# A change to a kernel

A Trainium2 kernel in Tile for eight cores. Each change is traced through the code before it is run; then its result is given, and at the end why.

## The inputs

From the reference program:

~~~python
kernel_name = 'mk_hybrid_d1_jaxref_r8_0cd0e3'
~~~

The reference program's inputs, by name, type and shape, before any split over the cores:

~~~text
L0_attn_a_x: bfloat16 [4, 512, 128]
L0_attn_a_proj_w: bfloat16 [2, 128, 512]
L0_attn_a_proj_b: bfloat16 [2, 512]
L0_attn_a_reto_w: bfloat16 [2, 128, 128]
L0_attn_a_reto_b: bfloat16 [2, 128]
L0_attn_a_ln1_g: bfloat16 [2, 128]
L0_attn_a_ln1_b: bfloat16 [2, 128]
L0_attn_a_ln2_g: bfloat16 [2, 128]
L0_attn_a_ln2_b: bfloat16 [2, 128]
L0_attn_a_ffn1_w: bfloat16 [2, 128, 512]
L0_attn_a_ffn1_b: bfloat16 [2, 512]
L0_attn_a_ffn2_w: bfloat16 [2, 512, 128]
L0_attn_a_ffn2_b: bfloat16 [2, 128]
L0_attn_a_lnf_g: bfloat16 [128]
L0_attn_a_lnf_b: bfloat16 [128]
L0_attn_b_Wq: bfloat16 [16, 128, 8]
L0_attn_b_Wk: bfloat16 [16, 128, 8]
L0_attn_b_Wv: bfloat16 [16, 128, 8]
L0_attn_b_Wo: bfloat16 [128, 128]
L0_attn_b_bo: bfloat16 [128]
L0_ffn_gate_w: bfloat16 [128, 8]
L0_ffn_w1: bfloat16 [8, 128, 512]
L0_ffn_w3: bfloat16 [8, 128, 512]
L0_ffn_w2: bfloat16 [8, 512, 128]
~~~

## The kernel

This version passes the check below. Lines that stand in the diff are not repeated here, as marked.

~~~python
from contextlib import ExitStack
import numpy as np
import ml_dtypes
from concourse import mybir
import concourse.bass as bass
AF = mybir.ActivationFunctionType
ALU = mybir.AluOpType
AX = mybir.AxisListType
F32 = mybir.dt.float32
BF = mybir.dt.bfloat16
HF = mybir.dt.float16
NEG = -1e30
EPS = 1e-5
def input_shard_spec():
    return {"L0_attn_a_x": (("core_a", "core_b"), None, None)}
def _tables():
    gamma = np.float32(1.0) - np.float32(2.0) ** (-5.0 - np.arange(16, dtype=np.float32))
    g = np.repeat(gamma.astype(np.float64), 8)
    hd = np.arange(128)
    r = np.arange(128)
    var = ((hd[:, None] % 32) // 8 == np.arange(4)[None, :]).astype(np.float64)
    block = (hd[:, None] // 8 == hd[None, :] // 8).astype(np.float64)
# ... lines 23 to 35 stand in the diff
        co = np.stack([one * half, g**256 if half == 0 else one, g**128, one * (1 - half)], 1)
        aug = np.zeros((128, 5))
        aug[9::32, 0] = -60000.0
        aug[10::32, 1] = -60000.0
        aug[8::32, 2:5] = 1.0
        aug[9::32, 3] = 60000.0 * (half == 0)
        aug[10::32, 4] = 60000.0 * (half == 1)
        pf.append(np.concatenate([co, aug], axis=1))
    return cb.astype(ml_dtypes.bfloat16), ch.astype(np.float16), np.stack(pf).astype(np.float32)
def kernel(tc, ins, outs):
    nc = tc.nc
    V, S, T, G, SP = nc.vector, nc.scalar, nc.tensor, nc.gpsimd, nc.sync
    out = outs[0]
    I = {k.replace("L0_attn_a_", "a_").replace("L0_attn_b_", "b_").replace("L0_ffn_", "f_"): v for k, v in ins.items()}
    cb_np, ch_np, pf_np = _tables()
    cb_d, ch_d, pf_d = nc.inline_tensor(cb_np, "cb"), nc.inline_tensor(ch_np, "ch"), nc.inline_tensor(pf_np, "pf")
    pid = nc.partition_id()
    half = pid % 2
    peer = (pid // 2) * 2 + (1 - half)
    groups = [list(range(8))]
    with (
        tc.sbuf_pool(name="const", bufs=1) as cp,
        tc.sbuf_pool(name="work", bufs=2) as wp,
    ):
        P = {}
        def pools(nbig, nsm, nacc):
            es = ExitStack()
            P["big"] = es.enter_context(tc.psum_pool(name="pbig", bufs=nbig))
# ... lines 64 to 69 stand in the diff
        def small(dt=F32, pool="sm"):
            return P[pool].tile([128, 512], dt, name="sm", tag=pool)
        def smallb():
# ... lines 73 to 79 stand in the diff
            return t
# ... lines 81 to 98 stand in the diff
        SP.dma_start(out=rows[:, 0:2, :], in_=I["a_reto_b"][:, :].unsqueeze(0).broadcast_to([128, 2, 128]))
        f1 = cp.tile([128, 2, 512], BF, name="f1")
        SP.dma_start(out=f1[:, 0, :], in_=I["a_ffn1_w"][0])
        fb = cp.tile([128, 2, 4], BF, name="fb")
        SP.dma_start(out=fb[:], in_=I["a_ffn1_b"][:, :].rearrange("l (p c) -> p l c", c=4))
        f2 = cp.tile([128, 2, 4, 128], BF, name="f2")
        SP.dma_start(out=f2[:, 0], in_=I["a_ffn2_w"][0].rearrange("(p c) d -> p c d", c=4))
        SP.dma_start(out=rows[:, 2:4, :], in_=I["a_ffn2_b"][:, :].unsqueeze(0).broadcast_to([128, 2, 128]))
        SP.dma_start(out=pw[:, 1, :], in_=I["a_proj_w"][1])
        SP.dma_start(out=f1[:, 1, :], in_=I["a_ffn1_w"][1])
        SP.dma_start(out=f2[:, 1], in_=I["a_ffn2_w"][1].rearrange("(p c) d -> p c d", c=4))
        SP.dma_start(out=rows[:, 4, :], in_=I["a_lnf_g"][:].unsqueeze(0).broadcast_to([128, 128]))
# ... lines 111 to 116 stand in the diff
        wqkv = cp.tile([128, 3, 16, 8], BF, name="wqkv")
        for k, nm in enumerate(("b_Wq", "b_Wk", "b_Wv")):
# ... lines 119 to 137 stand in the diff
        G.memset(mhalf[:], -0.5)
# ... lines 139 to 146 stand in the diff
            mv = wp.tile([128, n, 2], F32, name="mv" + tag, tag="mv")
            for t in range(n):
                V.bn_stats(st[:, t, :], x[:, t, :])
            for t in range(n):
                V.bn_aggr(mv[:, t, :], st[:, t, :])
            return mv
        def rsqrt(mv, n, tag, mul=None, add=EPS):
            ve = wp.tile([128, n], F32, name="ve" + tag, tag="ve")
            if mul is None:
                V.tensor_scalar(ve[:], mv, add, None, ALU.add)
            else:
                V.tensor_scalar(ve[:], mv, mul, add, ALU.mult, ALU.add)
            rs = wp.tile([128, n], F32, name="rs" + tag, tag="rs")
            G.tensor_tensor(rs[:], ve[:], mhalf[:, 0:n], ALU.pow)
            return rs
        def center(x, mv, rs, n, tag, fine=False):
            xc = wp.tile([128, n, 128], HF, name="xc" + tag, tag="xc%d" % n)
            dg = wp.tile([128, n, 128], HF, name="dg" + tag, tag="dg%d" % n)
            for t in range(n):
                V.tensor_scalar(xc[:, t, :], x[:, t, :], mv[:, t, 0:1], None, ALU.subtract)
            if fine:
                xl = wp.tile([128, n, 128], HF, name="xl" + tag, tag="xl%d" % n)
                for t in range(n):
                    V.scalar_tensor_tensor(xl[:, t, :], x[:, t, :], mv[:, t, 0:1], xc[:, t, :], ALU.subtract, ALU.subtract)
            p = small()
            for t in range(n):
                V.tensor_scalar(dg[:, t, :], ident, rs[:, t:t + 1], None, ALU.mult)
                T.matmul(p[:, t * 128:(t + 1) * 128], lhsT=xc[:, t, :], rhs=dg[:, t, :], start=True, stop=not fine)
                if fine:
                    T.matmul(p[:, t * 128:(t + 1) * 128], lhsT=xl[:, t, :], rhs=dg[:, t, :], start=False, stop=True)
            return p
        def ln_T(x, n, tag, fine=False):
            mv = stats(x, n, tag)
            return center(x, mv, rsqrt(mv[:, :, 1], n, tag), n, tag, fine)
        xr = cp.tile([128, 2, 128], F32, name="xr")
        ubuf = cp.tile([128, 2, 128], HF, name="ubuf")
        uall = cp.tile([128, 8, 256], HF, name="uall")
        def retention(l):
            nt = 4 if l == 0 else 2
# ... lines 186 to 303 stand in the diff
                inter(sR[:, 1], 2, 1)
# ... lines 305 to 310 stand in the diff
                inter(rB[:, 0], 2, 1)
                inter(rB[:, 1], 3, 1, True)
            gd = wp.tile([128, 256], HF, name="gd")
            po = small()
            for t in range(2):
                c = slice(t * 128, (t + 1) * 128)
                V.scalar_tensor_tensor(gd[:, c], ret[:, c], 0.5, gt[:, c], ALU.mult, ALU.mult)
                T.matmul(po[:, c], lhsT=gd[:, c], rhs=rw[:, l, :], start=True, stop=True)
# ... lines 319 to 340 stand in the diff
            V.tensor_tensor(xr[:], pf2[:, 0:256].rearrange("p (t c) -> p t c", t=2), xrb[:], ALU.add)
        with tc.manual_schedule(engines={ET.PE, ET.DVE, ET.Activation}):
# ... lines 343 to 362 stand in the diff
            xT = wp.tile([128, 256], HF, name="xTm")
            V.tensor_copy(xT[:], pt[:, 0:256])
            xTl = wp.tile([128, 256], HF, name="xTl")
            V.tensor_tensor(xTl[:], pt[:, 0:256], xT[:], ALU.subtract)
            pl = small()
            for t in range(2):
                T.matmul(pl[:, t * 8:(t + 1) * 8], lhsT=xT[:, t * 128:(t + 1) * 128], rhs=gwb[:], start=True, stop=False)
                T.matmul(pl[:, t * 8:(t + 1) * 8], lhsT=xTl[:, t * 128:(t + 1) * 128], rhs=gwb[:], start=False, stop=True)
            lg = wp.tile([128, 2, 8], F32, name="lg")
            V.tensor_copy(lg[:], pl[:, 0:16].rearrange("p (t e) -> p t e", t=2))
            mx = wp.tile([128, 2, 8], F32, name="mx")
            for t in range(2):
                V.max(out=mx[:, t, :], in_=lg[:, t, :])
            sm = wp.tile([128, 2], F32, name="smid")
            V.tensor_tensor(sm[:], mx[:, :, 0], mx[:, :, 1], ALU.add)
            df = wp.tile([128, 2, 8], F32, name="df")
            for t in range(2):
                V.tensor_scalar(df[:, t, :], lg[:, t, :], 2.0, sm[:, t:t + 1], ALU.mult, ALU.subtract)
            tg = wp.tile([128, 2, 8], F32, name="tg")
            S.activation(tg[:], df[:], AF.Tanh, scale=0.5)
            ge = wp.tile([128, 2, 8], F32, name="ge")
            for t in range(2):
                V.tensor_scalar(ge[:, t, :], lg[:, t, :], mx[:, t, 1:2], None, ALU.is_ge)
            gate = wp.tile([128, 2, 8], HF, name="gate")
            V.scalar_tensor_tensor(gate[:].rearrange("p t e -> p (t e)"), tg[:].rearrange("p t e -> p (t e)"), 1.0, ge[:].rearrange("p t e -> p (t e)"), ALU.add, ALU.mult)
            xg = wp.tile([128, 8, 256], HF, name="xg")
            acc = small()
            def gates(q):
                pg = big()
                for e4 in range(4):
                    e = 4 * q + e4
                    for t in range(2):
                        T.matmul(pg[:, e4 * 256 + t * 128: e4 * 256 + (t + 1) * 128], lhsT=gate[:, t, e:e + 1].broadcast_to([128, 128]), rhs=ident, start=True, stop=True)
                V.tensor_tensor(xg[:, 4 * q:4 * q + 4, :], pg[:].rearrange("p (e n) -> p e n", e=4), xT[:].unsqueeze(1).broadcast_to([128, 4, 256]), ALU.mult)
            def up(e, w, rhs):
                p = big()
                wv = w[:, e, :].rearrange("p (q c) -> p c q", c=4)
                for c in range(4):
                    T.matmul(p[:, c * 256:(c + 1) * 256], lhsT=wv[:, c, :], rhs=rhs, start=True, stop=True)
                return p
            sil = wp.tile([128, 8, 1024], HF, name="sil", bufs=1)
            hs = wp.tile([128, 8, 4, 256], HF, name="hs", bufs=1)
            def silu(e):
                a = up(e, w1, xT[:])
                S.activation(sil[:, e, :], a[:], AF.Silu)
            def down(e):
                for t in range(2):
                    for c in range(4):
                        T.matmul(acc[:, t * 128:(t + 1) * 128], lhsT=hs[:, e, c, t * 128:(t + 1) * 128], rhs=w2[:, e, c, :], start=(e == 0 and t == 0 and c == 0), stop=(e == 7 and c == 3), skip_group_check=True)
            silu(0)
            silu(1)
            gates(0)
            gates(1)
            for e in range(8):
                b = up(e, w3, xg[:, e, :])
                V.tensor_tensor(hs[:, e].rearrange("p c n -> p (c n)"), b[:], sil[:, e, :], ALU.mult)
                if e + 2 < 8:
                    silu(e + 2)
                if e > 0:
                    down(e - 1)
            down(7)
            xo = cp.tile([128, 2, 128], odt, name="xo" + nm)
# ... lines 425 to 438 stand in the diff
        pt = ln_T(x2, 2, "at")
        x2b = cp.tile([128, 2, 128], F32, name="x2b")
        G.tensor_tensor(x2b[:], x2[:], bo[:].unsqueeze(1).broadcast_to([128, 2, 128]), ALU.add)
        xTo = cp.tile([128, 2, 128], HF, name="xTo")
        V.tensor_copy(xTo[:], pt[:, 0:256].rearrange("p (t n) -> p t n", t=2))
        xall = cp.tile([128, 8, 256], HF, name="xall")
        with tc.collective(replica_groups=groups, shared_outs=[xall[:]], sems=1, stream="x") as cc:
            (recv,) = cc.sems
            n = cc.remote_dma_broadcast_einops(xall[:], xTo[:].rearrange("p t n -> p (t n)"), remote_sem=recv, repeat="R p f -> S p R f")
            cc.wait_inc(recv, n, acquire=[xall[:]])
        es.close()
        es = pools(2, 3, 1)
        xTp = cp.tile([128, 2, 128], HF, name="xTp")
# ... lines 452 to 458 stand in the diff
            p = big()
            for i in range(4):
                T.matmul(p[:, i * 256:(i + 1) * 256], lhsT=wx[:, w, i], rhs=src[:], start=True, stop=True)
            return p[:].rearrange("p (i t n) -> p i t n", i=4, t=2)
# ... lines 463 to 470 stand in the diff
        rc = wp.tile([128, 256], F32, name="rc")
        ao = wp.tile([128, 256], HF, name="ao")
        pTs = {}
        p1t = {}
        def p1mm(g, jp):
            t, il = grp[g]
            nb = 2 + 2 * t
# ... lines 478 to 484 stand in the diff
                    j = 2 * jp + jj
                    o = jj * 512 + ii * W
                    ops.append(lambda o=o, j=j, i=i, ii=ii: T.matmul(ps[:, o:o + W], lhsT=qx[32 * j:32 * j + 32, i, t, :], rhs=kx[32 * j:32 * j + 32, i, 0:nb, :], start=(ii == 0), stop=False, skip_group_check=True))
            def fin():
                for jj in range(2):
                    for ii in range(len(il)):
                        o = jj * 512 + (ii + 1) * W
                        T.matmul(ps[:, o - 256:o - 128], lhsT=identb, rhs=mN, start=False, stop=True, skip_group_check=True)
                V.tensor_reduce(nmx[:, t, il[0]:il[-1] + 1, 64 * jp + 8:64 * jp + 64:32].rearrange("p i j -> p j i"), ps[:].rearrange("p (j i n) -> p j i n", j=2, n=W), AX.X, ALU.max, negate=True)
            return ops, fin
        def q2(g):
            t, il = grp[g]
            pq = p1t[g]
            for ii, i in enumerate(il):
                T.matmul(pq[:, ii * 128:(ii + 1) * 128], lhsT=wx[:, 0, i], rhs=xTo[:, t, :], start=True, stop=False)
                T.matmul(pq[:, ii * 128:(ii + 1) * 128], lhsT=nmx[:, t, i, :], rhs=ident, start=False, stop=True)
            S.activation(qx2[:, il[0]:il[-1] + 1, t, :], pq[:, 0:128 * len(il)].rearrange("p (i n) -> p i n", n=128), AF.Identity, bias=aug(t))
        def p2mm(g, jp):
            t, il = grp[g]
            nb = 2 + 2 * t
            W = nb * 128
            if g not in pTs:
                pTs[g] = wp.tile([128, 4, len(il), W], HF, name="pT%d" % t, tag="pT", bufs=3)
            pT = pTs[g]
            if g >= 4:
                ps = big()
                pss = [ps[:, 0:512], ps[:, 512:1024]]
            else:
                pss = [small() for _ in range(2)]
            ops = []
            for ii, i in enumerate(il):
                for b in range(nb):
                    for jj in range(2):
                        j = 2 * jp + jj
                        o = ii * W + b * 128
                        ops.append(lambda o=o, j=j, i=i, b=b, ii=ii, jj=jj: T.matmul(pss[jj][:, o:o + 128], lhsT=kx[32 * j:32 * j + 32, i, b, :], rhs=qx2[32 * j:32 * j + 32, i, t, :], start=(ii == 0 and b == 0), stop=False, skip_group_check=True))
            def fin():
                for jj in range(2):
                    for ii in range(len(il)):
                        o = (ii + 1) * W
                        T.matmul(pss[jj][:, o - 256:o - 128], lhsT=identb, rhs=mT, start=False, stop=True, skip_group_check=True)
                    if g < 4:
                        S.activation(pT[:, 2 * jp + jj], pss[jj][:].rearrange("p (i n) -> p i n", n=W), AF.Exp, scale=float(1.0 / np.sqrt(8.0)))
                if g >= 4:
                    S.activation(pT[:, 2 * jp:2 * jp + 2], ps[:].rearrange("p (j i n) -> p j i n", j=2, n=W), AF.Exp, scale=float(1.0 / np.sqrt(8.0)))
            return ops, fin
        def both(a, b):
            (o1, f1_), (o2, f2_) = a, b
            n = max(len(o1), len(o2)) // 2
            for k in range(n):
                for o in (o1, o2):
                    for f in o[2 * k:2 * k + 2]:
                        f()
            f2_()
            f1_()
        def one(a):
            for f in a[0]:
                f()
            a[1]()
        def av(g, part):
            t, il = grp[g]
            pT = pTs[g]
            nb = 2 + 2 * t
            order = [b for b in range(nb) if b != nb - 2] + [nb - 2]
# ... lines 549 to 555 stand in the diff
        def norm(t):
            c = slice(t * 128, (t + 1) * 128)
# ... lines 558 to 564 stand in the diff
            S.activation(kx[:, :, 0::2, :], pk, AF.Identity, bias=aug(2))
            V.tensor_copy(xTp[:].rearrange("p t n -> p (t n)"), xall[:, bass.ds(peer, 1), :].rearrange("p o f -> p (o f)"))
            V.tensor_scalar(qx[:, :, 1, :], p[:, :, 1, :], aug(1), None, ALU.add)
            vproj(xTo, 0, V.tensor_copy)
# ... lines 569 to 575 stand in the diff
            one(p1mm(1, 0))
            q2(0)
            one(p1mm(1, 1))
            nd = small(pool="acc")
            for g in range(6):
                if g < 4:
                    both(p2mm(g, 0), p1mm(g + 2, 1))
                else:
                    one(p2mm(g, 0))
                if g < 5:
                    q2(g + 1)
                if g > 0:
                    av(g - 1, 0)
                if g < 4:
                    both(p2mm(g, 1), p1mm(g + 2, 0))
                else:
                    one(p2mm(g, 1))
                if g > 0:
                    av(g - 1, 1)
                if g == 2:
                    norm(0)
            av(5, 0)
            av(5, 1)
            norm(1)
        po = small()
        for t in range(2):
            T.matmul(po[:, t * 128:(t + 1) * 128], lhsT=ao[:, t * 128:(t + 1) * 128], rhs=woT[:], start=True, stop=True)
# ... lines 603 to 609 stand in the diff
            (recv,) = cc.sems
            n = cc.remote_dma_broadcast_einops(oall[:], x4[:].rearrange("p t n -> p (t n)"), remote_sem=recv, repeat="R p f -> S p R f")
            cc.wait_inc(recv, n, acquire=[oall[:]])
        ov = oall[:].rearrange("p (b h) (t d) -> p b h t d", h=2, t=2)
        od = out[:, :, :].rearrange("b (c p) d -> p b c d", p=128)
        for h in range(2):
            SP.dma_start(out=od[:, :, h, :], in_=ov[:, :, h, 0, :])
            S.dma_start(out=od[:, :, 3 - h, :], in_=ov[:, :, h, 1, :])
        es.close()
~~~

## The check

Each version is built for the chip and then run in the instruction-level simulator with its race detector on. The run must end, and the outputs must be finite and agree with the reference within bounds. A version can fail by a data race, a semaphore race, a deadlock, NaN or inf, wrong values, a read of memory that it has not written, or a refusal by the build. The simulator fills memory that was never written with NaN and refuses most reads of bytes that still belong to an earlier tile. Tile gives a tile its slot at its first write; tiles of one tag take their slots in the order in which the code first writes them, while other ready work may be reordered; a deadlock over slots is found when the kernel is built.

## Change 1, to the kernel above

~~~diff
--- before.py
+++ after.py
@@ -23,13 +23,12 @@
     ident = np.eye(128)
     tri = (r[None, :] >= r[:, None]).astype(np.float64)
     onesexp = np.broadcast_to((np.arange(32)[None, :] // 8 == np.arange(4)[:, None]).astype(np.float64).reshape(1, 128), (128, 128))
-    wvmask = np.broadcast_to(var.T.reshape(1, 512), (128, 512))
     causal_n = np.where(r[None, :] <= r[:, None], 0.0, NEG)
-    cb = np.concatenate([ident, tri, block, onesexp, wvmask, causal_n, causal_n.T], axis=1)
+    cb = np.concatenate([onesexp, ident, causal_n, causal_n.T], axis=1)
     tq = g[:, None] ** r[None, :]
     tk = (g[:, None] ** -r[None, :].astype(float))[:, None, :] * var[:, :, None]
     tkl = g[None, :] ** (128.0 - r[:, None])
-    ch = np.concatenate([ident, tq, tk.reshape(128, 512), tkl], axis=1)
+    ch = np.concatenate([ident, tq, tk.reshape(128, 512), tkl, tri, block], axis=1)
     pf = []
     for half in (0, 1):
         one = np.ones(128)
@@ -64,6 +63,8 @@
             P["sm"] = es.enter_context(tc.psum_pool(name="psm", bufs=nsm))
             if nacc:
                 P["acc"] = es.enter_context(tc.psum_pool(name="pacc", bufs=nacc))
+            else:
+                P["fp"] = es.enter_context(tc.psum_pool(name="pfill", bufs=1)).tile([128, 512], F32, name="fillp")
             return es
         def big():
             return P["big"].tile([128, 1024], F32, name="big", tag="big")
@@ -73,7 +74,7 @@
             return small(BF)
         def smallh():
             return small(HF)
-        es = pools(2, 4, 0)
+        es = pools(2, 3, 0)
         def load(shape, dt, src, name, eng=SP):
             t = cp.tile(shape, dt, name=name)
             eng.dma_start(out=t[:], in_=src)
@@ -81,18 +82,19 @@
         S.preload_act_table(AF.Gelu)
         x0 = cp.tile([128, 4, 128], BF, name="x0")
         xd = I["a_x"][0]
-        offs = (half, 1 - half, 3 - half, half + 2)
-        for s in (0, 2, 1, 3):
-            SP.dma_start(out=x0[:, s, :], in_=xd[bass.ds(offs[s] * 128, 128), :])
-        ch = load(list(ch_np.shape), HF, ch_d[:, :], "cht", S)
+        pa = S.partition_id() % 2
+        for eng, s, off in ((SP, 0, half), (SP, 2, 3 - half), (S, 1, 1 - pa), (S, 3, pa + 2)):
+            eng.dma_start(out=x0[:, s, :], in_=xd[bass.ds(off * 128, 128), :])
+        ch = load(list(ch_np.shape), HF, ch_d[:, :], "cht")
         vec = cp.tile([16, 128], BF, name="vec")
-        for k, nm in enumerate(("a_ln1_g", "a_ln1_b", "a_ln2_g", "a_ln2_b")):
-            S.dma_start(out=vec[2 * k:2 * k + 2, :], in_=I[nm][:, :])
+        S.dma_start(out=vec[0:2, :], in_=I["a_ln1_g"][:, :])
+        S.dma_start(out=vec[2:4, :], in_=I["a_ln1_b"][:, :])
         S.dma_start(out=vec[8:16, :], in_=I["a_proj_b"][:, :].rearrange("l (c d) -> (l c) d", c=4))
         pw = cp.tile([128, 2, 512], BF, name="pw")
         SP.dma_start(out=pw[:, 0, :], in_=I["a_proj_w"][0])
         brow = load([1, 2, 512], BF, I["a_proj_b"][:, :].unsqueeze(0), "brow", S)
-        cb = load(list(cb_np.shape), BF, cb_d[:, :], "cbt", S)
+        S.dma_start(out=vec[4:6, :], in_=I["a_ln2_g"][:, :])
+        S.dma_start(out=vec[6:8, :], in_=I["a_ln2_b"][:, :])
         pf = load([128, pf_np.shape[2]], F32, pf_d[bass.ds(half, 1), :, :].rearrange("o p f -> p (o f)"), "pft")
         rw = load([128, 2, 128], BF, I["a_reto_w"][:, :, :].rearrange("l d f -> d l f"), "rw")
         rows = cp.tile([128, 6, 128], BF, name="rows")
@@ -111,6 +113,7 @@
         SP.dma_start(out=rows[:, 5, :], in_=I["a_lnf_b"][:].unsqueeze(0).broadcast_to([128, 128]))
         lnf = rows[:, 4:6, :]
         gwb = load([128, 8], BF, I["f_gate_w"][:, :], "gwb")
+        cb = load(list(cb_np.shape), BF, cb_d[:, :], "cbt")
         w1 = load([128, 8, 512], BF, I["f_w1"][:, :, :].rearrange("e d f -> d e f"), "w1")
         w3 = load([128, 8, 512], BF, I["f_w3"][:, :, :].rearrange("e d f -> d e f"), "w3")
         w2 = load([128, 8, 4, 128], BF, I["f_w2"][:, :, :].rearrange("e (p c) d -> p e c d", c=4), "w2")
@@ -119,19 +122,19 @@
             SP.dma_start(out=wqkv[:, k, :, :], in_=I[nm][:, :, :].rearrange("h d k -> d h k"))
         wo = load([128, 128], BF, I["b_Wo"][:, :], "wo")
         bo = load([128, 128], BF, I["b_bo"][:].unsqueeze(0).broadcast_to([128, 128]), "bo")
-        identb, tri, block = cb[:, 0:128], cb[:, 128:256], cb[:, 256:384]
-        onesexp = cb[:, 384:512].rearrange("p (i c) -> p i c", i=4)
-        wvmask = cb[:, 512:1024].rearrange("p (i c) -> p i c", i=4)
-        mN, mT = cb[:, 1024:1152], cb[:, 1152:1280]
+        onesexp = cb[:, 0:128].rearrange("p (i c) -> p i c", i=4)
+        identb, mN, mT = cb[:, 128:256], cb[:, 256:384], cb[:, 384:512]
         ident, tq = ch[:, 0:128], ch[:, 128:256]
         tk = ch[:, 256:768].rearrange("p (i n) -> p i n", i=4)
-        tkl = ch[:, 768:896]
+        tkl, tri, block = ch[:, 768:896], ch[:, 896:1024], ch[:, 1024:1152]
         co = lambda c: pf[:, c:c + 1]
         aug = lambda c: pf[:, 4 + c:5 + c]
         def fill(n):
-            p = small()
             for _ in range(n):
-                T.matmul(p[:, 0:256], lhsT=identb, rhs=cb[:, 0:256], start=True, stop=True)
+                T.matmul(P["fp"][:, 0:256], lhsT=ident, rhs=ch[:, 0:256], start=True, stop=True)
+        def table(func, dep):
+            tt = wp.tile([128, 1], F32, name="tbl", tag="tbl")
+            S.activation(tt[:], dep, func, scale=0.0)
         ones = cp.tile([1, 128], HF, name="ones")
         G.memset(ones[:], 1.0)
         mhalf = cp.tile([128, 4], F32, name="mhalf")
@@ -139,8 +142,14 @@
         vT = cp.tile([128, 16], F32, name="vT")
         hb = cp.tile([128, 2], F32, name="hb")
         b1 = cp.tile([128, 2, 4], F32, name="b1")
-        wvx = cp.tile([128, 3, 4, 128], BF, name="wvx")
-        bvx = cp.tile([1, 2, 4, 128], BF, name="bvx")
+        vxr = cp.tile([128, 2, 2, 544], HF, name="vxr")
+        G.memset(vxr[:], 0.0)
+        vxa = cp.tile([128, 4, 544], HF, name="vxa")
+        G.memset(vxa[:], 0.0)
+        def diag(v):
+            return v.rearrange("p (i x) -> p i x", x=136)[:, :, 0:128].rearrange("p i (j c) -> p i j c", c=32)[:, :, :, 0:8]
+        def heads(v):
+            return v.rearrange("p (j i d) -> p i j d", i=4, d=8)
         ET = mybir.EngineType
         def stats(x, n, tag):
             st = wp.tile([128, n, 6], F32, name="st" + tag, tag="st")
@@ -186,118 +195,127 @@
             own = [0, 2] if l == 0 else [0, 1]
             if l == 0:
                 mv = stats(x0, 4, "0")
-                pt = center(x0, mv, rsqrt(mv[:, :, 1], 4, "00", 1.0 + EPS, EPS * EPS), 4, "0")
-                vt = smallb()
-                T.transpose(vt[:, 0:16], vec[:], identb[0:16, 0:16])
+                rs00 = rsqrt(mv[:, :, 1], 4, "00", 1.0 + EPS, EPS * EPS)
+                vt = small()
+                T.matmul(vt[:, 0:16], lhsT=vec[:], rhs=ident[0:16, 0:16], start=True, stop=True)
                 V.tensor_copy(vT[:], vt[:, 0:16])
+                V.tensor_scalar(hb[:], vT[:, 8:16].rearrange("p (l c) -> p l c", l=2)[:, :, 3], 0.5, None, ALU.mult)
+                pt = center(x0, mv, rs00, 4, "0")
             else:
+                fill(14)
                 pt = ln_T(xr, 2, "a1")
             xT = wp.tile([128, nt, 128], HF, name="xT%d" % l)
-            V.tensor_scalar(xT[:], pt[:, 0:nt * 128].rearrange("p (t n) -> p t n", t=nt), vT[:, l:l + 1], vT[:, 2 + l:3 + l], ALU.mult, ALU.add)
             if l == 0:
-                V.tensor_scalar(hb[:], vT[:, 8:16].rearrange("p (l c) -> p l c", l=2)[:, :, 3], 0.5, None, ALU.mult)
                 rs = rsqrt(mv[:, 0::2, 1], 2, "01")
+                pv4 = pt[:].rearrange("p (t n) -> p t n", t=4)
+                V.tensor_scalar(xT[:, 0::2, :], pv4[:, 0::2, :], vT[:, l:l + 1], vT[:, 2 + l:3 + l], ALU.mult, ALU.add)
+                S.activation(xT[:, 1::2, :], pv4[:, 1::2, :], AF.Identity, bias=vT[:, 2 + l:3 + l], scale=vT[:, l:l + 1])
+            else:
+                V.tensor_scalar(xT[:, 0, :], pt[:, 0:128], vT[:, l:l + 1], vT[:, 2 + l:3 + l], ALU.mult, ALU.add)
+                S.activation(xT[:, 1, :], pt[:, 128:256], AF.Identity, bias=vT[:, 2 + l:3 + l], scale=vT[:, l:l + 1])
             xo_ap = xT[:, 0::2, :] if l == 0 else xT[:]
             pbias = lambda c: vT[:, 8 + 4 * l + c:9 + 4 * l + c]
             kvs = [0, 1, 3] if l == 0 else [0, 1]
             kn = wp.tile([128, 3, 128], HF, name="kn")
             vn = wp.tile([128, 3, 128], HF, name="vn")
             qk = big()
+            vx = vxr[:, l]
             def kvrow(u, t):
                 pk = small()
                 T.matmul(pk[:, 0:256], lhsT=xT[:, t, :], rhs=pw[:, l, 128:384], start=True, stop=False)
                 T.matmul(pk[:, 0:256], lhsT=ones[:], rhs=brow[:, l, 128:384], start=False, stop=True)
                 V.tensor_tensor(kn[:, u, :], pk[:, 0:128], tkl, ALU.mult)
                 S.copy(vn[:, u, :], pk[:, 128:256])
+                if t in own:
+                    S.copy(diag(vx[:, own.index(t)]), heads(pk[:, 128:256]))
             def states():
                 pu = small()
                 n = len(kvs)
                 for u in range(n):
                     T.matmul(pu[:, u * 128:(u + 1) * 128], lhsT=kn[:, u, :], rhs=vn[:, u, :], start=True, stop=True)
                 return pu
-            if l == 1:
+            T.matmul(qk[:, 512:768], lhsT=pw[:, l, 128:256], rhs=xo_ap, start=True, stop=True)
+            T.matmul(qk[:, 0:256], lhsT=pw[:, l, 0:128], rhs=xo_ap, start=True, stop=True)
+            kx = wp.tile([128, 4, 2, 128], HF, name="kx")
+            qT = wp.tile([128, 2, 128], HF, name="qT")
+            scT = wp.tile([128, 2, 4, 4, 128], HF, name="scT")
+            def kxe(t):
+                V.scalar_tensor_tensor(kx[:, :, t, :], qk[:, 512 + t * 128:640 + t * 128].unsqueeze(1).broadcast_to([128, 4, 128]), pbias(1), tk, ALU.add, ALU.mult)
+            def scores(t):
+                ps = [big(), big()]
+                for i in range(4):
+                    for j in range(4):
+                        T.matmul(ps[j // 2][:, j % 2 * 512 + i * 128: j % 2 * 512 + (i + 1) * 128], lhsT=kx[32 * j:32 * j + 32, i, t, :], rhs=qT[32 * j:32 * j + 32, t, :], start=True, stop=True)
+                d = [scT[:, t, 2 * jp:2 * jp + 2].rearrange("p j i n -> p (j i) n") for jp in range(2)]
+                src = [p[:].rearrange("p (a n) -> p a n", n=128) for p in ps]
+                V.tensor_tensor(d[0], src[0], tri.unsqueeze(1).broadcast_to([128, 8, 128]), ALU.mult)
+                S.copy(d[1], src[1])
+                G.affine_select(out=d[1], in_=d[1], pattern=[[0, 8], [1, 128]], compare_op=ALU.is_ge, fill=0.0, base=0, channel_multiplier=-1)
+            def qeva():
+                V.scalar_tensor_tensor(qT[:], qk[:, 0:256].rearrange("p (t n) -> p t n", t=2), pbias(0), tq.unsqueeze(1).broadcast_to([128, 2, 128]), ALU.add, ALU.mult)
+            qs = wp.tile([128, 4, 128], HF, name="qs")
+            xob = wp.tile([128, 256], HF, name="xob")
+            th = wp.tile([128, 256], HF, name="th")
+            gt = wp.tile([128, 256], HF, name="gt")
+            xrb = wp.tile([128, 2, 128], F32, name="xrb", tag="xrb")
+            def gate():
+                pxo = small()
+                T.matmul(pxo[:, 0:256], lhsT=pw[:, l, 384:512], rhs=xo_ap, start=True, stop=True)
+                S.activation(xob[:], pxo[:, 0:256], AF.Identity, bias=pbias(3))
+                S.activation(th[:], pxo[:, 0:256], AF.Tanh, bias=hb[:, l:l + 1], scale=0.5)
+            def scaled():
+                for c in range(4):
+                    S.activation(qs[:, c, :], qT[:, min(c, 1), :], AF.Copy, scale=co(c))
+            if l == 0:
+                kxe(0)
+                qeva()
+                kvrow(0, 0)
+                kxe(1)
+                scores(0)
+                kvrow(1, 1)
+                kvrow(2, 3)
+                pu = states()
+                sR = wp.tile([128, 3, 128], HF, name="sR")
+                pk2 = small()
+                T.matmul(pk2[:, 0:128], lhsT=xT[:, 2, :], rhs=pw[:, l, 256:384], start=True, stop=False)
+                T.matmul(pk2[:, 0:128], lhsT=ones[:], rhs=brow[:, l, 256:384], start=False, stop=True)
+                S.copy(diag(vx[:, 1]), heads(pk2[:, 0:128]))
+                V.tensor_tensor(sR[:], pu[:, 0:384].rearrange("p (t c) -> p t c", t=3), block.unsqueeze(1).broadcast_to([128, 3, 128]), ALU.mult)
+                scores(1)
+                gate()
+                scaled()
+                for t in range(2):
+                    G.tensor_scalar(xr[:, t, :], x0[:, 2 * t, :], mv[:, 2 * t, 0:1], rs[:, t:t + 1], ALU.subtract, ALU.mult)
+            else:
                 kvrow(0, 0)
                 kvrow(1, 1)
-            T.matmul(qk[:, 512:768], lhsT=pw[:, l, 128:256], rhs=xo_ap, start=True, stop=True)
-            T.matmul(qk[:, 0:256], lhsT=pw[:, l, 0:128], rhs=xo_ap, start=True, stop=True)
-            if l == 1:
+                kxe(0)
+                qeva()
                 pu = states()
-            kx = wp.tile([128, 4, 2, 128], HF, name="kx")
-            qT = wp.tile([128, 2, 128], HF, name="qT")
-            def kxe(t):
-                V.scalar_tensor_tensor(kx[:, :, t, :], qk[:, 512 + t * 128:640 + t * 128].unsqueeze(1).broadcast_to([128, 4, 128]), pbias(1), tk, ALU.add, ALU.mult)
-            kxe(0)
-            V.scalar_tensor_tensor(qT[:], qk[:, 0:256].rearrange("p (t n) -> p t n", t=2), pbias(0), tq.unsqueeze(1).broadcast_to([128, 2, 128]), ALU.add, ALU.mult)
-            if l == 1:
                 V.tensor_tensor(ubuf[:], pu[:, 0:256].rearrange("p (t c) -> p t c", t=2), block.unsqueeze(1).broadcast_to([128, 2, 128]), ALU.mult)
                 with tc.collective(replica_groups=groups, shared_outs=[uall[:]], sems=1, stream="u") as cc:
                     (recv,) = cc.sems
                     n = cc.remote_dma_broadcast_einops(uall[:], ubuf[:].rearrange("p t c -> p (t c)"), remote_sem=recv, repeat="R p f -> S p R f")
                     cc.wait_inc(recv, n, acquire=[uall[:]])
-            kxe(1)
-            qs = wp.tile([128, 4, 128], HF, name="qs")
-            for c in range(4):
-                G.tensor_scalar(qs[:, c, :], qT[:, min(c, 1), :], co(c), None, ALU.mult)
-            vx = wp.tile([128, 2, 4, 128], HF, name="vx")
-            def vxp(t):
-                pv = small()
-                T.matmul(pv[:], lhsT=xT[:, own[t], :], rhs=wvx[:, l], start=True, stop=False)
-                T.matmul(pv[:], lhsT=ones[:], rhs=bvx[:, l], start=False, stop=True)
-                S.copy(vx[:, t], pv[:].rearrange("p (i c) -> p i c", i=4))
-            scT = wp.tile([128, 2, 4, 4, 128], HF, name="scT")
-            def scores(t, jp):
-                ps = big()
-                for i in range(4):
-                    for jj in range(2):
-                        j = 2 * jp + jj
-                        T.matmul(ps[:, jj * 512 + i * 128: jj * 512 + (i + 1) * 128], lhsT=kx[32 * j:32 * j + 32, i, t, :], rhs=qT[32 * j:32 * j + 32, t, :], start=True, stop=True)
-                d = scT[:, t, 2 * jp:2 * jp + 2].rearrange("p j i n -> p (j i) n")
-                src = ps[:].rearrange("p (a n) -> p a n", n=128)
-                if jp == 0:
-                    V.tensor_tensor(d, src, tri.unsqueeze(1).broadcast_to([128, 8, 128]), ALU.mult)
-                else:
-                    S.copy(d, src)
-                    G.affine_select(out=d, in_=d, pattern=[[0, 8], [1, 128]], compare_op=ALU.is_ge, fill=0.0, base=0, channel_multiplier=-1)
-            if l == 0:
-                for q in range(2):
-                    V.tensor_tensor(wvx[:, q], pw[:, q, 256:384].unsqueeze(1).broadcast_to([128, 4, 128]), wvmask, ALU.mult) if q == 0 else None
-                    G.tensor_tensor(bvx[:, q], brow[:, q, 256:384].unsqueeze(1).broadcast_to([1, 4, 128]), wvmask[0:1], ALU.mult)
-            scores(0, 1)
-            scores(0, 0)
-            vxp(0)
-            scores(1, 1)
-            scores(1, 0)
-            pxo = small()
-            T.matmul(pxo[:, 0:256], lhsT=pw[:, l, 384:512], rhs=xo_ap, start=True, stop=True)
-            if l == 0:
-                for u, t in enumerate(kvs):
-                    kvrow(u, t)
-                pu = states()
-                sR = wp.tile([128, 3, 128], HF, name="sR")
-                V.tensor_tensor(sR[:], pu[:, 0:384].rearrange("p (t c) -> p t c", t=3), block.unsqueeze(1).broadcast_to([128, 3, 128]), ALU.mult)
-            vxp(1)
-            xob = wp.tile([128, 256], HF, name="xob")
-            S.activation(xob[:], pxo[:, 0:256], AF.Identity, bias=pbias(3))
-            th = wp.tile([128, 256], HF, name="th")
-            S.activation(th[:], pxo[:, 0:256], AF.Tanh, bias=hb[:, l:l + 1], scale=0.5)
-            if l == 0:
-                for t in range(2):
-                    V.tensor_scalar(xr[:, t, :], x0[:, 2 * t, :], mv[:, 2 * t, 0:1], rs[:, t:t + 1], ALU.subtract, ALU.mult)
-            xrb = wp.tile([128, 2, 128], F32, name="xrb", tag="xrb")
+                scores(0)
+                kxe(1)
+                fill(4)
+                scores(1)
+                gate()
+                scaled()
             G.tensor_tensor(xrb[:], xr[:], rows[:, l:l + 1, :].broadcast_to([128, 2, 128]), ALU.add)
-            gt = wp.tile([128, 256], HF, name="gt")
             V.scalar_tensor_tensor(gt[:], th[:], 1.0, xob[:], ALU.add, ALU.mult)
             ret = small()
-            def av(t, jp):
+            def av(t):
                 for i in range(4):
-                    for j in (2 * jp, 2 * jp + 1):
-                        T.matmul(ret[32 * j:32 * j + 32, t * 128:(t + 1) * 128], lhsT=vx[:, t, i, 32 * j:32 * j + 32], rhs=scT[:, t, j, i, :], start=(t == 0 and i == 0), stop=False, skip_group_check=True, tile_position=(0, 32 * j))
+                    for j in range(4):
+                        T.matmul(ret[32 * j:32 * j + 32, t * 128:(t + 1) * 128], lhsT=vx[:, t, 128 * i + 32 * j:128 * i + 32 * j + 32], rhs=scT[:, t, j, i, :], start=(t == 0 and i == 0), stop=False, skip_group_check=True, tile_position=(0, 32 * j))
             def inter(R, c, t, stop=False):
                 T.matmul(ret[:, t * 128:(t + 1) * 128], lhsT=R, rhs=qs[:, c, :], start=False, stop=stop, skip_group_check=True)
-            av(0, 0)
-            av(0, 1)
-            av(1, 0)
-            av(1, 1)
+            fill(4)
+            av(0)
+            fill(2)
+            av(1)
             if l == 0:
                 inter(sR[:, 1], 0, 0)
                 inter(sR[:, 0], 1, 1)
@@ -305,6 +323,7 @@
                 inter(sR[:, 2], 3, 1, True)
             else:
                 rB = wp.tile([128, 2, 128], HF, name="rB")
+                fill(2)
                 V.tensor_copy(rB[:].rearrange("p t c -> p (t c)"), uall[:, bass.ds(peer, 1), :].rearrange("p o f -> p (o f)"))
                 inter(ubuf[:, 0], 1, 1)
                 inter(rB[:, 0], 0, 0)
@@ -319,22 +338,23 @@
             V.tensor_tensor(xr[:], po[:, 0:256].rearrange("p (t c) -> p t c", t=2), xrb[:], ALU.add)
         def ffn(l):
             xrb = wp.tile([128, 2, 128], F32, name="xrb", tag="xrb")
+            fill(14)
             if l == 0:
                 V.tensor_copy(b1[:], fb[:])
             pt = ln_T(xr, 2, "f%d" % l)
             G.tensor_tensor(xrb[:], xr[:], rows[:, 2 + l:3 + l, :].broadcast_to([128, 2, 128]), ALU.add)
             xT2 = wp.tile([128, 256], HF, name="xT2")
-            V.tensor_scalar(xT2[:], pt[:, 0:256], vT[:, 4 + l:5 + l], vT[:, 6 + l:7 + l], ALU.mult, ALU.add)
-            if l == 0:
-                V.tensor_tensor(wvx[:, 1], pw[:, 1, 256:384].unsqueeze(1).broadcast_to([128, 4, 128]), wvmask, ALU.mult)
+            V.tensor_scalar(xT2[:, 0:128], pt[:, 0:128], vT[:, 4 + l:5 + l], vT[:, 6 + l:7 + l], ALU.mult, ALU.add)
+            S.activation(xT2[:, 128:256], pt[:, 128:256], AF.Identity, bias=vT[:, 6 + l:7 + l], scale=vT[:, 4 + l:5 + l])
             hh = wp.tile([128, 4, 256], HF, name="hh")
             f1v = f1[:, l, :].rearrange("p (q c) -> p c q", c=4)
-            ph = [big(), big()]
+            ph = [big(), big(), small(), small()]
             for c in range(4):
-                d = ph[c % 2][:, (c // 2) * 512:(c // 2) * 512 + 256]
+                d = ph[c][:, 0:256]
                 T.matmul(d, lhsT=f1v[:, c, :], rhs=xT2[:], start=True, stop=True)
                 S.activation(hh[:, c, :], d, AF.Gelu, bias=b1[:, l, c:c + 1])
             pf2 = small()
+            fill(3)
             for c in range(4):
                 for t in range(2):
                     T.matmul(pf2[:, t * 128:(t + 1) * 128], lhsT=hh[:, c, t * 128:(t + 1) * 128], rhs=f2[:, l, c, :], start=(c == 0 and t == 0), stop=(c == 3), skip_group_check=True)
@@ -343,20 +363,19 @@
             for l in range(2):
                 retention(l)
                 ffn(l)
-        def normalize(x, mv, rs, n, dt, tag):
-            xh = wp.tile([128, n, 128], dt, name="xh" + tag, tag="xh" + str(dt))
-            for t in range(n):
-                V.tensor_scalar(xh[:, t, :], x[:, t, :], mv[:, t, 0:1], rs[:, t:t + 1], ALU.subtract, ALU.mult)
-            return xh
         es.close()
-        es = pools(3, 2, 0)
+        es = pools(2, 3, 0)
+        x0b = cp.tile([128, 2, 128], F32, name="x0b")
+        G.tensor_tensor(x0b[:], x0[:, 0::2, :], lnf[:, 1:2, :].broadcast_to([128, 2, 128]), ALU.add)
+        x1 = cp.tile([128, 2, 128], F32, name="x1")
+        fill(14)
         mv = stats(xr, 2, "lf")
         rs = rsqrt(mv[:, :, 1], 2, "lf")
-        xhf = normalize(xr, mv, rs, 2, F32, "lf")
-        x1 = cp.tile([128, 2, 128], F32, name="x1")
-        V.tensor_tensor(xhf[:], xhf[:], lnf[:, 0:1, :].broadcast_to([128, 2, 128]), ALU.mult)
-        V.tensor_tensor(xhf[:], xhf[:], lnf[:, 1:2, :].broadcast_to([128, 2, 128]), ALU.add)
-        V.tensor_tensor(x1[:], xhf[:], x0[:, 0::2, :], ALU.add)
+        xhf = wp.tile([128, 2, 128], F32, name="xhf")
+        for t in range(2):
+            V.scalar_tensor_tensor(xhf[:, t, :], xr[:, t, :], mv[:, t, 0:1], lnf[:, 0, :], ALU.subtract, ALU.mult)
+        for t in range(2):
+            V.scalar_tensor_tensor(x1[:, t, :], xhf[:, t, :], rs[:, t:t + 1], x0b[:, t, :], ALU.mult, ALU.add)
         def moe(x, odt, nm):
             fill(14)
             pt = ln_T(x, 2, nm, True)
@@ -425,14 +444,13 @@
             V.scalar_tensor_tensor(xo[:].rearrange("p t c -> p (t c)"), acc[:, 0:256], 0.5, x[:].rearrange("p t c -> p (t c)"), ALU.mult, ALU.add)
             return xo
         x2 = moe(x1, F32, "m0")
-        V.tensor_tensor(wvx[:, 2], wqkv[:, 2].rearrange("p h k -> p (h k)").unsqueeze(1).broadcast_to([128, 4, 128]), wvmask, ALU.mult)
         wx = cp.tile([128, 2, 4, 128], BF, name="wx")
         G.memset(wx[:], 0.0)
         for k in range(2):
             for i in range(4):
                 G.tensor_copy(wx[:, k, i].rearrange("p (j c) -> p j c", j=4)[:, :, 0:8], wqkv[:, k].rearrange("p (j i) d -> p i j d", i=4)[:, i])
-        pwo = smallb()
-        T.transpose(pwo[:, 0:128], wo[:], identb)
+        pwo = small()
+        T.matmul(pwo[:, 0:128], lhsT=wo[:], rhs=ident, start=True, stop=True)
         woT = cp.tile([128, 128], BF, name="woT")
         V.tensor_copy(woT[:], pwo[:, 0:128])
         fill(14)
@@ -452,7 +470,6 @@
         qx = cp.tile([128, 4, 2, 128], HF, name="qx")
         qx2 = cp.tile([128, 4, 2, 128], HF, name="qx2")
         kx = cp.tile([128, 4, 4, 128], HF, name="kxb")
-        vx = cp.tile([128, 4, 4, 128], HF, name="vxb")
         nmx = cp.tile([128, 2, 4, 128], HF, name="nmx")
         V.memset(nmx[:], 0.0)
         def proj(w, src):
@@ -463,8 +480,8 @@
         def vproj(src, o, cp_):
             for t in range(2):
                 pv = small()
-                T.matmul(pv[:], lhsT=src[:, t, :], rhs=wvx[:, 2], start=True, stop=True)
-                cp_(vx[:, 2 * t + o], pv[:].rearrange("p (i c) -> p i c", i=4))
+                T.matmul(pv[:, 0:128], lhsT=src[:, t, :], rhs=wqkv[:, 2].rearrange("p h k -> p (h k)"), start=True, stop=True)
+                cp_(diag(vxa[:, 2 * t + o]), heads(pv[:, 0:128]))
         nd = None
         first = [True] * 4
         grp = [(0, (0, 1)), (0, (2, 3))] + [(1, (i,)) for i in range(4)]
@@ -478,7 +495,7 @@
             W = nb * 128
             ps = big()
             p1t[g] = ps
-            T.matmul(ps[:, 0:256], lhsT=identb, rhs=cb[:, 0:256], start=True, stop=True, skip_group_check=True)
+            T.matmul(ps[:, 0:256], lhsT=identb, rhs=cb[:, 128:384], start=True, stop=True, skip_group_check=True)
             ops = []
             for ii, i in enumerate(il):
                 for jj in range(2):
@@ -549,7 +566,7 @@
             for b in order[part * nb // 2:(part + 1) * nb // 2]:
                 for ii, i in enumerate(il):
                     for j in range(4):
-                        T.matmul(nd[32 * j:32 * j + 32, t * 128:(t + 1) * 128], lhsT=vx[:, b, i, 32 * j:32 * j + 32], rhs=pT[:, j, ii, b * 128:(b + 1) * 128], start=first[j], stop=False, skip_group_check=True, tile_position=(0, 32 * j))
+                        T.matmul(nd[32 * j:32 * j + 32, t * 128:(t + 1) * 128], lhsT=vxa[:, b, 128 * i + 32 * j:128 * i + 32 * j + 32], rhs=pT[:, j, ii, b * 128:(b + 1) * 128], start=first[j], stop=False, skip_group_check=True, tile_position=(0, 32 * j))
                         first[j] = False
                     for j in range(4):
                         T.matmul(nd[32 * j:32 * j + 32, 256 + t * 128:256 + (t + 1) * 128], lhsT=onesexp[:, i, :], rhs=pT[:, j, ii, b * 128:(b + 1) * 128], start=False, stop=(t == 1 and i == 3 and b == order[-1]), skip_group_check=True, tile_position=(0, 32 * j))
@@ -558,7 +575,7 @@
             V.reciprocal(rc[:, c], nd[:, 256 + t * 128:384 + t * 128])
             V.tensor_tensor(ao[:, c], nd[:, c], rc[:, c], ALU.mult)
         with tc.manual_schedule(engines={ET.PE, ET.DVE, ET.Activation}):
-            S.preload_act_table(AF.Exp)
+            table(AF.Exp, xTo[:, 0, 0:1])
             p = proj(0, xTo)
             V.tensor_scalar(qx[:, :, 0, :], p[:, :, 0, :], aug(0), None, ALU.add)
             pk = proj(1, xTo)
@@ -569,7 +586,6 @@
             p = proj(1, xTp)
             S.activation(kx[:, :, 1, :], p[:, :, 0, :], AF.Identity, bias=aug(3))
             S.activation(kx[:, :, 3, :], p[:, :, 1, :], AF.Identity, bias=aug(4))
-            fill(3)
             one(p1mm(0, 0))
             one(p1mm(0, 1))
             vproj(xTp, 1, S.copy)
@@ -603,7 +619,7 @@
         x3 = cp.tile([128, 2, 128], F32, name="x3")
         V.tensor_tensor(x3[:], po[:, 0:256].rearrange("p (t c) -> p t c", t=2), x2b[:], ALU.add)
         es.close()
-        es = pools(3, 2, 0)
+        es = pools(2, 3, 0)
         x4 = moe(x3, BF, "m1")
         oall = cp.tile([128, 8, 256], BF, name="oall")
         with tc.collective(replica_groups=groups, shared_outs=[oall[:]], sems=1, stream="o") as cc:
~~~

### Trace

1. The hunks in order.
 - Tables: `cb` becomes onesexp, ident, causal_n, causal_n.T (512 columns). `ch` gains tri and block (1152 columns). wvmask goes.
 - `pools`: with nacc = 0 a one-buffer pool holds `P["fp"]`, tile fillp [128,512] F32. The first call becomes `pools(2, 3, 0)`, from 2, 4, 0.
 - Loads: x0 is split over SP and S, `vec` rows are loaded in another order, and cb loads later.
 - Slices of cb and ch move. `fill` writes `P["fp"]`. `table` is new.
 - wvx and bvx go. Zeroed vxr and vxa (544 columns per block) come, with `diag` and `heads`.
 - `retention` is reordered: `scores(t)` now takes two big tiles at once, and kvrow also writes vx.
 - `ffn`: ph is two big and two small tiles, with fills added.
 - Final norm: x0b, x1 and xhf are rewritten. Later pools become `pools(2, 3, 0)`.
 - Attention b: V goes through vxa, the mask start reads `cb[:, 128:384]`, `fill(3)` goes, and the preload becomes `table`.

2. Are the table slices right? ch is 128 + 128 + 512 + 128 + 128 + 128 = 1152, so tkl 768:896, tri 896:1024 and block 1024:1152 agree. cb is 4 × 128 = 512, so `identb, mN, mT` at 128, 256 and 384 agree. `cb[:, 128:384]` is ident and causal_n, a 256-wide rhs for `ps[:, 0:256]`. That matmul has start=True and leaves finite values, and the `ii == 0` op then restarts the bank, so its width of 256 does no harm. Closed.

3. Do the block-diagonal values match their reader? `diag` writes element (i, j, d) at 136i + 32j + d. `av` takes columns 128i + 32j to +32 as lhsT, so the value sits at row 8i + d inside that slice, and head (j, i) gets 32j + 8i + d, which is the order of hd in `var`. The last element, i = 3, j = 3, d = 7, is at 408 + 96 + 7 = 511. The view's last block ends at 408 + 128 = 536, inside 544. Unwritten places are zeros from `G.memset(vxr[:], 0.0)` and the same for vxa. Closed.

4. Does PSUM have room? A big tile is [128,1024] F32, 4 KiB per partition, two banks. `pools(2, 3, 0)` is 2·2 + 3 + 1 = 8 banks. `pools(2, 3, 1)` is 4 + 3 + 1 = 8. The Trainium skill's PSUM page gives eight 2 KiB banks per partition, so it is full but fits. Under `pools(2, 3, 1)` the name `P["fp"]` would point into a closed pool, but `fill(3)` is removed there and the last moe's `fill(14)` follows the new `pools(2, 3, 0)`. Closed.

5. Do three small slots suffice in retention 0? First writes: vt, pt, kvrow 0, kvrow 1, kvrow 2, pu, pk2, pxo, ret, po. kvrow 1 needs vt's slot, whose readers come earlier. kvrow 2 needs pt's slot, read by the two xT lines before. pu needs kvrow 0's, whose V and S readers are earlier. Later ones follow the same chain with readers earlier in the code. Closed.

6. Do two big slots suffice in retention 0? qk takes one. Its readers are `kxe(0)`, `qeva()` and `kxe(1)`. The printed order for l == 0 is kxe(0), qeva, kvrow(0, 0), kxe(1), scores(0). All readers of qk precede the two tiles of `ps = [big(), big()]`. scores(0) then takes both slots, and scores(1) takes them again after the V and S readers of the first pair. This layer closes.

7. Does the same hold for l == 1? The order there is `kxe(0)`, `qeva()`, `pu = states()`, ubuf, the collective, `scores(0)`, `kxe(1)`. Now `kxe(1)`, which reads `qk[:, 512 + t * 128:640 + t * 128]` with t = 1, stands after scores(0). Before it, qk occupies one of two slots, and both tiles of ffn(0)'s ph have been read by Gelu. Trip i = 0, j = 0 writes `ps[0]` and takes the second slot. Trip j = 1 writes ps[0] too. Trip i = 0, j = 2 is the first write of `ps[1]`, a third tile of tag big, and no slot is free.

8. Can any slot be freed? The qk slot is freed by its last reader, `kxe(1)` on V. The ps[0] slot is freed by `V.tensor_tensor(d[0], src[0], ...)`, which reads all of ps[0]. ps[0] needs the matmuls i = 1, 2, 3 with j = 0, 1, and these stand behind the i = 0, j = 2 matmul on T.

9. Could V run `kxe(1)` ahead of that read? The loop `for l in range(2): retention(l)` is inside `with tc.manual_schedule(engines={ET.PE, ET.DVE, ET.Activation})`, so PE and DVE keep the code's order. On V the masked read of ps[0] comes first and `kxe(1)` after it. The cycle: T at (0, 2) waits for qk's release; that waits for kxe(1); kxe(1) is behind the masked read; the masked read waits for T's later matmuls into ps[0]. The cycle contains no timing.

10. Could the other path free something? S reads only ps[1] in scores, and G's affine_select works on scT in SBUF. Neither holds or frees a big slot. In the version before, `scores(t, jp)` took one tile per call and kxe(1) stood before every scores call, so at most two tiles were needed; both properties are gone for l = 1.

11. Remaining places. ffn's ph uses two big and two small tiles beside pt, and pf2 comes later, after pt's two readers: the three small slots hold pt, ph[2] and ph[3], and pf2 reuses pt's. `T.matmul(vt[:, 0:16], lhsT=vec[:], rhs=ident[0:16, 0:16])` contracts 16 rows, all loaded. `x0b` reads x0 and lnf, both loaded. `table` reads one written column with scale 0.0. None of them fails on the printed lines.

12. The certain fault is the slot cycle in retention 1: qk, ps[0] and ps[1] need three slots of a two-slot tag before the line that frees one can be issued. No earlier failure was found in tables, bank counts or layouts. The forecast is that the build reports a deadlock over the big PSUM slots.

Verdict before the run: it deadlocks (chance of passing: 4 in 100).

### Result

The version deadlocked.

~~~text
concourse.bass_interp.DeadlockException: Deadlock detected!
Tile big_513 (needed by I-516, InstMatmult from kernel.py::248) is waiting for a slot of tag 'big' (without tag= or offset=, a tile's tag is its name) of pool 'pbig' (bufs=2); all of that tag's slots are held by big_478, big_512.
If the tiles on a line above must be live at the same time, raise bufs= for their tag or give some of them another tag.
Core 0, ins I-517, InstMatmult from kernel.py::248 deadlocked waiting for instruction I-516, InstMatmult from kernel.py::248 to start in instruction I-517
Core 0, ins I-518, InstMatmult from kernel.py::248 deadlocked waiting for instruction I-517, InstMatmult from kernel.py::248 to start in instruction I-518
Core 0, ins I-522, InstMatmult from kernel.py::248 deadlocked waiting for instruction I-519, InstMatmult from kernels/tile_own_8
~~~

## Trying a fix

Steps 7 to 9 hold. Waiting big_513 is `ps[1]` in retention 1, needed by I-516, the i = 0, j = 2 matmul; holders big_478 and big_512 are qk and `ps[0]`. Qk's last reader must precede `scores(0)`. The message is cut after I-519.

~~~diff
--- before.py
+++ after.py
@@ -298,6 +298,6 @@
                     n = cc.remote_dma_broadcast_einops(uall[:], ubuf[:].rearrange("p t c -> p (t c)"), remote_sem=recv, repeat="R p f -> S p R f")
                     cc.wait_inc(recv, n, acquire=[uall[:]])
+                kxe(1)
                 scores(0)
-                kxe(1)
                 fill(4)
                 scores(1)
~~~

With `kxe(1)` ahead of `scores(0)`, every reader of qk precedes the first writes of the score pair, as in retention 0, so two big slots suffice. `scores(1)` reuses slots whose V and S readers stand earlier. The swap adds no tile; PSUM stays at eight banks. Small tiles in both layers and the big tiles in moe also follow earlier readers. The remaining risk is a fault the build stop hid, such as a race or wrong values. Chance of passing: 84 in 100.

The patched version passed the check.

The run confirms that two `big` slots suffice with the pair swapped; it was not run on a chip, and no hunk was tested alone. The patch cures the fault. "Qk's last reader must precede `scores(0)`" is too strong: by the order of the queues it need only stand before the masked read of `ps[0]` on V, a placing that was not run. The patch gives up layer 1's placing of `kxe(1)` behind that read. Another place to mend, also not run, is the matmul loop in `scores`: if the eight matmuls into `ps[0]` all stood before the first into `ps[1]`, the masked read could free `ps[0]`'s slot for `ps[1]`, with `kxe(1)` left behind it.

## Why change 1 failed

The deciding rule comes from the message and the kept engine order: a tile waits until a slot of its tag is free, and the reader that frees it must not wait, directly or through the kept engine order, for work that stands behind the waiting tile's first write. Here `kxe(1)` stands behind the masked read of `ps[0]`, which waits for matmuls behind the first write of `ps[1]`. Before the change `scores(t, jp)` took one `big` tile per call and `kxe(1)` stood ahead of every call, so `qk` had no reader left when the scores began.

On a chip. The build stops while the instructions are being ordered, so no program exists and nothing reaches a chip.

The trace in hindsight. The forecast was right. One remark is false, in step 10: S's copy is the reader of `ps[1]`, so it would free that tile's `big` slot; in layer 1 `ps[1]` never gets a slot, so the step's conclusion stands. Step 7 decided it by counting the third `big` tile at i = 0, j = 2 in layer 1, and step 9 closed the way out through V. Step 6's clearance of layer 0 stands in the code, since `kxe(1)` precedes `scores(0)` there. The pass of the patched version settles the table slices, the diagonal layout and the bank totals for the checker.

To carry over. When a helper is changed to take two tiles of a tag at once, count per layer every tile of that tag still awaiting a reader. Where the new tiles bring the count above the slots, check that some reader that frees one does not wait, directly or through the kept engine order, for work behind the first write of the tile that lacks a slot.
